# A change to a kernel

A Trainium2 kernel in raw Bass. Each change is traced through the code before it is run; then its result is given, and at the end why.

## The inputs

From the reference program:

~~~python
kernel_name = 'mk_conv_seq_d1_conv_nchw256_6c61c6'
~~~

The reference program's inputs, by name, type and shape:

~~~text
x: float32 [8, 256, 96, 96]
L0_conv_qkv_w: float32 [768, 256]
L0_conv_qkv_b: float32 [768]
L0_conv_proj_w: float32 [256, 256]
L0_conv_proj_b: float32 [256]
L0_conv_lpe_w: float32 [256, 1, 3, 3]
L0_conv_lpe_b: float32 [256]
L0_conv_lpe_scale: float32 [1]
L0_conv_rpb_table: float32 [529, 8]
L0_conv_ec_w: float32 [1, 1, 3, 3]
L0_conv_bn1_g: float32 [1]
L0_conv_bn1_b: float32 [1]
L0_conv_nl_w: float32 [1, 1]
L0_conv_nl_b: float32 [1]
L0_conv_fr_w: float32 [256, 256, 1, 1]
L0_conv_bn2_g: float32 [256]
L0_conv_bn2_b: float32 [256]
~~~

## The kernel

This version passes the check below. Parts that the changes do not touch are left out, as marked.

~~~python
import math
from contextlib import ExitStack
import numpy as np
import concourse.bass as bass
from concourse import mybir
from concourse.alu_op_type import AluOpType as ALU
ACT = mybir.ActivationFunctionType
AX = mybir.AxisListType
F32 = mybir.dt.float32
U32 = mybir.dt.uint32
C, H, W = 256, 96, 96
HEADS, WS, HD = 8, 12, 32
L = WS * WS
HL = L // 2
CT = C // 128
HG = 4
LC = 5
QN = 2 * L + 16
NS = H // WS
NP = W // (2 * WS)
NT = NP * 4
SW = WS * W
SCALE = HD ** -0.5
# ... lines 24 to 27 left out
def shape_constants():
# ... lines 29 to 33 left out
    rowsum = dct.sum(1)
    shifts = np.zeros((96, 3, 96))
    for d in range(3):
# ... lines 37 to 52 stand in the diff
def build(nc, a, out, B):
    NSTRIP = B * NS
    yscr = nc.dram_tensor("y_scratch", [B, C, HW], F32, kind="Internal").ap()
    bscr = nc.dram_tensor("bias_scratch", [L, HEADS, L], F32, kind="Internal").ap()
    x = a["x"]
    with ExitStack() as ctx:
        def sb(name, shape):
            return ctx.enter_context(nc.sbuf_tensor(name, shape, F32))
        def sem(name):
            return ctx.enter_context(nc.semaphore(name))
        wqkv = sb("wqkv", [128, CT, 3 * C])
        wproj = sb("wproj", [128, CT, C])
        negbias = sb("negbias", [128, CT, LC, L])
# ... lines 66 to 72 stand in the diff
        pb = sb("pb", [96, C])
        lw = sb("lw", [128, CT, 9])
        lb = sb("lb", [128, CT])
        mask = sb("mask", [96, B, 96])
# ... lines 77 to 79 left out
        tick = sb("tick", [128, 4])
        AH = sb("AH", [128, C * 96])
        xs = [sb(f"xs{i}", [128, CT, WS + 2, W]) for i in range(2)]
        WORKN = 18056
        work = sb("work", [128, WORKN])
        used = {}
        def carve(phase, *shape):
            n = int(np.prod(shape))
            at = used.get(phase, 0)
            used[phase] = at + n
            assert at + n <= WORKN, (phase, at + n)
            v = work[:, at:at + n]
            names = "abcd"[:len(shape)]
# ... lines 93 to 108 stand in the diff
        mrow = carve("a", WS)
        rowt = [carve("a", C) for _ in range(2)]
        wfr = carve("f", CT, C)
# ... lines 112 to 118 left out
        def upper(i):
            at = 128 * 96 + i * CT * 384
# ... lines 121 to 144 left out
        ones96 = carve("n", 96)
        NB1 = AH[0:96, 0:128 * 96].rearrange("p (k c) -> p k c", c=128)
        NF = AH[:, 128 * 96:128 * 96 + 96 * 96].rearrange("p (k l) -> p k l", l=96)
# ... lines 148 to 164 stand in the diff
        n_x = [sem(f"n_x{i}") for i in range(8)]
        f_in = [sem(f"f_in{i}") for i in range(8)]
# ... lines 167 to 173 stand in the diff
            values = [v if isinstance(v, int) else eng.snap(v) for _, v in waits]
            for value in values:
                eng.compute_val(value)
            eng.wait_ge(S["consts_in"], 16 * NCONST)
            for (which, _), value in zip(waits, values):
                eng.wait_ge(which, value)
# ... lines 180 to 196 stand in the diff
            for dst, src in (
# ... lines 198 to 204 stand in the diff
                (lb[:], a["lpe_b"]),
                (bn2[:, 0, :], a["bn2_g"]),
                (bn2[:, 1, :], a["bn2_b"]),
                (shift[0:96], a["c_shift"].rearrange("p (a b) -> p a b", a=3)),
            ):
                sy.dma_start(dst, src).then_inc(S["consts_in"], 16)
# ... lines 211 to 226 left out
            def load_strip(b, s, par, where):
                xi = x[bass.ds(b, 1)].rearrange("b (t p) h w -> p (b t) h w", p=128)
                rows = [(0, s * WS - 1, 1), (1, s * WS, WS), (WS + 1, s * WS + WS, 1)]
                for at, r0, n in rows:
                    if (where == "top" and at == 0) or (where == "bottom" and at == WS + 1):
                        src = a["c_zero"].rearrange("p (t h w) -> p t h w", t=CT, h=1)
                        n = 1
                    else:
                        src = xi[:, :, bass.ds(r0, n), :]
# ... lines 236 to 242 stand in the diff
            def image(b, last):
                with sy.Fori(1, NS // 2 - 1) as i:
# ... lines 245 to 289 left out
        def _(g):
            g.memset(negbias[:], 0.0).then_inc(S["setup_pool"], 1)
            g.memset(emap, 0.0).then_inc(S["setup_pool"], 1)
# ... lines 293 to 299 stand in the diff
                wait_apart(g, (S["n_erow"], u + 1))
                for j in range(4):
                    g.dma_start(emt[24 * j:24 * j + 24, :], erows[32 * j:32 * j + 1, :]
                                .rearrange("p (k l) -> p k l", l=96)).then_inc(S["n_emt"], 16)
# ... lines 304 to 315 left out
            g.wait_ge(S["bias_rows"], 16 * L)
            for j in range(HG):
                g.dma_start(negbias[:, :, j, :], bscr[0:128, j:j + HG + 1:HG, :]).then_inc(S["bias_in"], 16)
                g.dma_start(negbias[32 * j:32 * j + L - 128, :, HG, :],
                            bscr[128:L, j:j + HG + 1:HG, :]).then_inc(S["bias_in"], 16)
            if both < B * CT:
                with g.Fori(both, B * CT) as u:
# ... lines 323 to 329 stand in the diff
                        if p == NP:
                            wait_apart(g, (S[f"xs_in{1 - par}"], (n + par) * 24 + 48))
                        if p >= 2:
                            wait_apart(g, (S["piece"], (n * NP + p - 2) * NPC + 6))
                        for ct in range(CT):
                            last = g.tensor_copy(
                                xw[p % 2][:, ct, 0:2 * L].rearrange("p (v h w) -> p v h w", v=2, w=WS),
# ... lines 337 to 350 stand in the diff
                                        rden[t % 4].unsqueeze(2).broadcast_to([128, LC, L - 128]),
                                        ALU.mult).then_inc(S["norm_done"], 1)
                        g.tensor_tensor(sp[t % 4][:, :, L - 128:L], sp[t % 4][:, :, L - 128:L],
                                        rden[t % 4].unsqueeze(2).broadcast_to([128, LC, 128]),
                                        ALU.mult).then_inc(S["norm_done"], 1)
                    if first:
                        wait_apart(g, (S["xs_in0"], n * 24 + 48))
                        windows(0)
                        windows(1)
                        for i in range(2):
                            g.memset(q_sb[i][:, :, 2 * L:QN], 0.0).then_inc(S["q_pad"], 1)
# ... lines 362 to 380 stand in the diff
                with g.Fori(0, NCH // 2) as i:
                    for par in range(2):
# ... lines 383 to 394 left out
            for k in range(8):
                g.wait_ge(f_out[k], 16 * B)
# ... lines 397 to 413 stand in the diff
                               ACT.Copy).then_inc(S["m_cmap"], 1)
            act.wait_ge(S["m_sqrt_in"], 1)
            act.activation(sc[0:96, 12:13], sc[0:96, 11:12], ACT.Sqrt).then_inc(S["m_sqrt"], 1)
            act.wait_ge(S["m_ab"], 1)
            for b in range(B):
                act.activation(le[0:96, b, :], cmap[0:96, b, :], ACT.Relu, bias=sc[0:96, 14:15],
                               scale=sc[0:96, 13:14], accum_out=accb[0:96, b:b + 1]).then_inc(S["m_le"], 1)
            act.wait_ge(S["m_pool"], 1)
            act.activation(ngb[0:96], ps[0:96, 4, 0:B], ACT.Sigmoid, bias=sc[0:96, 3:4],
                           scale=sc[0:96, 16:17]).then_inc(S["m_ng"], 1)
            act.wait_ge(S["m_le"], B)
# ... lines 425 to 445 stand in the diff
                            o = act.activation(v_sb[p % 2][:, k - 4], ps[:, psM, 0:C + CT * HD], ACT.Copy)
                        o.then_inc(S["piece_out"], 1)
                    def exps(t):
                        for c in range(LC):
                            act.wait_ge(S["sb_ready"], n * 80 + LC * t + c + 1)
                            o = act.activation(sp[t % 4][:, c, :], sp[t % 4][:, c, :], ACT.Exp, scale=-1.0,
# ... lines 452 to 466 stand in the diff
                        for i in range(4):
                            piece_out(i)
                        exps(0)
# ... lines 470 to 492 stand in the diff
                act.wait_ge(S["image_done"], b * 4 + 4)
                def b1_out(q, par):
# ... lines 495 to 532 left out
            with act.Fori(0, B) as b:
                for k in range(8):
                    act.wait_ge(f_in[k], b * 16 + 16)
                    act.activation(fb[k], fb[k], ACT.Gelu, scale=bn2s[:, 4, k // 4:k // 4 + 1],
                                   bias=bn2s[:, 5, k // 4:k // 4 + 1]).then_inc(f_gelu[k], 1)
        @block.vector
        def _(v):
# ... lines 540 to 545 stand in the diff
                    base = u * 8
                    for kk in range(24):
                        v.wait_ge(S["n_f"], u * 24 + kk + 1)
                        v.tensor_reduce(mm[:, 0, kk:kk + 1], NF[:, 4 * kk:4 * kk + 4, :], AX.XY, ALU.max)
                        last = v.tensor_reduce(mm[:, 1, kk:kk + 1], NF[:, 4 * kk:4 * kk + 4, :], AX.XY, ALU.min)
                    last.then_inc(S["n_chain"], 1)
                    v.wait_ge(S["n_chain"], base + 1)
                    v.tensor_reduce(mx[:, 0:1], mm[:, 0, :], AX.X, ALU.max).then_inc(S["n_chain"], 1)
                    v.tensor_reduce(mx[:, 1:2], mm[:, 1, :], AX.X, ALU.min).then_inc(S["n_chain"], 1)
                    v.wait_ge(S["n_chain"], base + 2)
                    v.tensor_scalar(mx[:, 2:3], mx[:, 0:1], 1e-6, None, ALU.add).then_inc(S["n_chain"], 1)
                    v.wait_ge(S["n_chain"], base + 4)
                    v.reciprocal(mx[:, 2:3], mx[:, 2:3]).then_inc(S["n_chain"], 1)
                    v.wait_ge(S["n_chain"], base + 5)
                    v.tensor_copy(rrep, mx[:, 2:3].broadcast_to([128, 32])).then_inc(S["n_r"], 1)
                    v.wait_ge(S["n_e"], u + 1)
                    v.tensor_copy(mx[:, 3:4], ps[:, 7, 511:512]).then_inc(S["n_chain"], 1)
                    v.wait_ge(S["n_chain"], base + 6)
                    v.tensor_scalar(erows[:], ps[:, 3:8, :].rearrange("p n k -> p (n k)")[:, 0:2304], mx[:, 3:4], None,
# ... lines 565 to 571 stand in the diff
                    else:
                        v.wait_ge(S["n_chain"], base - 1)
                        v.tensor_tensor(eb, eb, emt, ALU.add).then_inc(S["n_chain"], 1)
                    v.wait_ge(S["n_chain"], base + 7)
                    v.tensor_copy(mx[:, 0:1], mx[:, 2:3]).then_inc(S["n_chain"], 1)
                    v.wait_ge(S["n_chain"], base + 8)
# ... lines 578 to 583 left out
            v.tensor_scalar(esum[:], esum[:], 1.0 / C, None, ALU.mult).then_inc(S["n_ec"], 1)
# ... lines 585 to 615 left out
            v.tensor_tensor(mask[:], le[0:96], ngb[0:96].unsqueeze(2).broadcast_to([96, B, 96]),
                            ALU.mult).then_inc(S["m_done"], 1)
            v.wait_ge(S["bias_in"], 16 * NBIAS)
            v.tensor_scalar(negbias[:], negbias[:], -1.0, None, ALU.mult).then_inc(S["setup_vec"], 1)
# ... lines 620 to 631 stand in the diff
                                out=sp[t % 4][:, c, :], in0=psS[c],
                                in1=negbias[:, t % 2, c, :], scale=1.0, scalar=BIG, op0=ALU.add, op1=ALU.min,
                                accum_out=mn[t % 4][:, c:c + 1]).then_inc(S["sb_ready"], 1)
                    def recip(t):
# ... lines 636 to 691 stand in the diff
                    v.wait_ge(S["f2"], b * NCH + q + 1)
                    v.tensor_copy(msb[par][0:96], ps[0:96, 2 + par, 384:388])
# ... lines 694 to 731 left out
                for ct in range(CT):
                    dst = agg[:, ct, bass.ds(b, 1), :].rearrange("p b s -> p (b s)")
# ... lines 734 to 755 left out
        def _(pe):
            def mmul(o, l, r, start=True, stop=True):
# ... lines 758 to 765 stand in the diff
                    if q >= 3:
                        pe.wait_ge(S["n_b1"], u * 32 + q - 2)
                    for i in range(4):
# ... lines 769 to 785 stand in the diff
                        mmul(ps[32 * j:32 * j + 32, 3 + n, 0:w], rrep, flat[:, 2304 * j + 512 * n:2304 * j + 512 * n + w])
# ... lines 787 to 792 stand in the diff
                                           eye[0:96, 0:96])
            last.then_inc(S["n_et"], 1)
# ... lines 795 to 802 left out
            mmul(ps[0:96, 2, 0:1], ones96[0:96], sc[0:96, 7:8]).then_inc(S["m_mean"], 1)
            pe.wait_ge(S["m_var_in"], 1)
            mmul(ps[0:96, 3, 0:1], ones96[0:96], sc[0:96, 10:11]).then_inc(S["m_var"], 1)
            pe.wait_ge(S["m_le"], B)
            mmul(ps[0:96, 4, 0:B], ones96[0:96], accb[0:96]).then_inc(S["m_pool"], 1)
# ... lines 808 to 814 stand in the diff
                        if k == 0:
                            pe.wait_ge(S["xw_ready"], n * NP + p + 1)
                        if i:
# ... lines 818 to 825 stand in the diff
                            for kt in range(CT):
                                mmul(ps[:, psM, 0:C], xp[:, kt, t0 + L - 128:t0 + L], wqkv[:, kt, 2 * C:3 * C],
                                     start=kt == 0, stop=kt == CT - 1)
                            for kt in range(CT):
                                wv = wqkv[:, kt, 2 * C:3 * C].rearrange("p (g j d) -> p g j d", g=CT, j=HG)
                                for j in range(HG):
# ... lines 832 to 914 stand in the diff
                def f1(q):
                    if q >= 2:
# ... lines 917 to 986 left out
def kernel(**inputs):
# ... lines 988 to 990 left out
    B = arrays["x"].shape[0]
# ... lines 992 to 998 left out
~~~

## The check

Each version is built for the chip and then run in the instruction-level simulator with its race detector on. The run must end, and the outputs must be finite and agree with the reference within bounds. A version can fail by a data race, a semaphore race, a deadlock, NaN or inf, wrong values, a read of memory that it has not written, or a refusal by the build. The simulator fills memory that was never written with NaN and refuses most reads of bytes that still belong to an earlier tile.

## Change 1, to the kernel above

~~~diff
--- before.py
+++ after.py
@@ -37,16 +37,12 @@
         for y in range(96):
             if 0 <= y + d - 1 < 96:
                 shifts[y + d - 1, d, y] = 1
-    blocks = np.zeros((128, HG, 32))
-    for j in range(HG):
-        blocks[32 * j:32 * j + 32, j] = 1
     f = lambda a: np.ascontiguousarray(a, np.float32)
     return {
         "c_dct": f(np.concatenate([dct, rowsum[:, None]], 1)),
         "c_mean": f(np.repeat(rowsum[:, None] / (96 * 96), 96, 1)),
         "c_inv": f(inv),
         "c_shift": f(shifts.reshape(96, 288)),
-        "c_block": f(blocks.reshape(128, 128)),
         "c_eye": f(np.eye(128)),
         "c_zero": f(np.zeros((128, CT * W))),
     }
@@ -66,7 +62,6 @@
         dct = sb("dct", [96, 97])
         meanm = sb("meanm", [96, 96])
         inv = sb("inv", [96, 96])
-        block1 = sb("block1", [128, HG, 32])
         eye = sb("eye", [128, 128])
         qb = sb("qb", [128, 6])
         nqb = sb("nqb", [128, CT])
@@ -93,16 +88,18 @@
             return v if len(shape) == 1 else v.rearrange(
                 f"p ({' '.join(names)}) -> p {' '.join(names)}", **dict(zip(names[1:], shape[1:])))
         A = AH[0:96, :].rearrange("p (c h) -> p c h", h=96)
-        xw = [carve("a", CT, 2 * L) for _ in range(2)]
+        xwin = carve("a", 2, CT, 2 * L)
+        xw = [xwin[:, i] for i in range(2)]
         q_sb = [carve("a", CT, QN) for _ in range(2)]
         k_sb = [carve("a", CT, 2 * L) for _ in range(2)]
         v_sb = [carve("a", 2, C + CT * HD) for _ in range(2)]
-        qbd = [carve("a", HG, 32) for _ in range(2)]
         sp = [carve("a", LC, L) for _ in range(4)]
         pt = [carve("a", HG + 1, L) for _ in range(2)]
         rest = [carve("a", LC, 32) for _ in range(4)]
-        ostrip = carve("a", CT, WS, W)
-        lpe = carve("a", CT, WS, W)
+        ostrip = [carve("a", CT, WS, W) for _ in range(2)]
+        HS = WS // 2
+        lpe = [carve("a", CT, HS, W) for _ in range(2)]
+        lpe_end = xwin.rearrange("p i t n -> p (i t n)").rearrange("p (t h w) -> p t h w", t=CT, h=HS)
         mn = [carve("a", LC) for _ in range(4)]
         den = [carve("a", LC) for _ in range(4)]
         rden = [carve("a", LC) for _ in range(4)]
@@ -148,17 +145,18 @@
         ps = ctx.enter_context(nc.psum_tensor("ps", [128, 8, 512], F32))
         psS = [ps[:, c % HG, L * (c // HG):L * (c // HG) + L] for c in range(LC)]
         psT = ps[:, 4, :].rearrange("p (h q) -> p h q", h=HG)
+        psRow = 3
         psTL = ps[:, 5, 0:128]
         psTR = ps[:, 5, 128:128 + L]
         psO = ps[:, 6, 0:L]
         psM = 7
         S = {n: sem(n) for n in (
             "consts_in taps_in setup_vec setup_pool bias_rows bias_in "
-            "n_st1 n_b1 n_st2 n_f n_chain n_r n_e n_free n_erow n_emt n_et n_ec "
+            "n_st1 n_b1 n_st2 n_f n_chain n_r n_e n_erow n_emt n_et n_ec "
             "m_band m_conv m_cmap m_chain m_mean_in m_mean m_var_in m_var m_sqrt_in m_sqrt m_ab m_le m_pool "
             "m_ng m_sig m_done "
-            "wfr_in q_pad xs_in0 xs_in1 xw_ready piece piece_out qbd_ready scores sb_ready exp_done rden_ready norm_done "
-            "ptrans pt_a pt_d av o_out lpe_step row_ps row_mask a_row mrow_ready image_done "
+            "wfr_in q_pad xs_in0 xs_in1 xw_ready piece piece_out scores sb_ready exp_done rden_ready norm_done "
+            "ptrans prest pt_a pt_d av o_out lpe_step row_ps row_mask a_row mrow_ready image_done "
             "f1 b1_ready f2 abs_ready tg_ready gate_ready g_ready i1 h_ready xc_in0 xc_in1 zps z_ready yps y_ready "
             "stat y_out0 y_out1 agg_step "
             "bnf_step bnf_sqrt_in bnf_sqrt bnf_ready").split()}
@@ -167,7 +165,7 @@
         f_gelu = [sem(f"f_gelu{i}") for i in range(8)]
         f_out = [sem(f"f_out{i}") for i in range(8)]
         fb = [AH[:, 2304 * i:2304 * (i + 1)] for i in range(8)]
-        NCONST, NTAPS, NBIAS = 14, 6, 2 * HG
+        NCONST, NTAPS, NBIAS = 13, 6, 2 * HG
         def bc(v, n):
             return v.rearrange("(a n) -> a n", a=1).broadcast_to([n, v.shape[0]])
         def wait_apart(eng, *waits):
@@ -180,17 +178,24 @@
         NPC = 6
         def pieces_at(t, last):
             p, k = (t + 1) // 4 + 1, (t + 1) % 4
-            return [] if last and p >= NP else [NPC * p + i for i in ((0, 1), (2, 3), (4,), (5,))[k]]
+            return [] if last and p >= NP else [NPC * p + i for i in ((0,), (1, 2), (3,), (4, 5))[k]]
+        def row_at(t):
+            return t - 2 if 2 <= t < 8 else t - 4 if t >= 10 else None
+        def rows_before(t):
+            return sum(row_at(i) is not None for i in range(t))
+        def taps_at(t, head, last):
+            share = lambda i, n: list(range(18 * i // n, 18 * (i + 1) // n))
+            if t < 8:
+                return [] if head else [(1, k) for k in share(t, 8)]
+            if not last:
+                return [(0, k) for k in share(t - 8, 8)]
+            return [(0, k) for k in share(t - 8, 5)] if t < 13 else [(1, k) for k in share(t - 13, 3)]
         def each_strip(eng, strip):
-            with eng.Fori(0, NS - 1) as s:
-                strip(s, False)
-            strip(NS - 1, True)
-        def each_strip_by_parity(eng, strip):
+            strip(0, 0, head=True)
             with eng.Fori(0, NS // 2 - 1) as i:
-                strip(i * 2, 0, False)
-                strip(i * 2 + 1, 1, False)
-            strip(NS - 2, 0, False)
-            strip(NS - 1, 1, True)
+                strip(i * 2 + 1, 1)
+                strip(i * 2 + 2, 0)
+            strip(NS - 1, 1, last=True)
         block = ctx.enter_context(nc.Block())
         @block.sync
         def _(sy):
@@ -198,7 +203,7 @@
                 (wqkv[:], a["wqkvT"].rearrange("(t p) n -> p t n", p=128)),
                 (wproj[:], a["wprojT"].rearrange("(t p) n -> p t n", p=128)),
                 (dct[:], a["c_dct"]), (meanm[:], a["c_mean"]), (inv[:], a["c_inv"]),
-                (block1[:].rearrange("p a b -> p (a b)"), a["c_block"]), (eye[:], a["c_eye"]),
+                (eye[:], a["c_eye"]),
                 (qb[:], a["qkv_b"]),
                 (pb[:], bc(a["proj_b"], 96)),
                 (lw[:], a["lpe_w"].rearrange("(t p) n -> p t n", p=128)),
@@ -236,7 +241,7 @@
                     sy.dma_start(xs[par][:, :, at:at + n, :], src).then_inc(S[f"xs_in{par}"], 16)
             def after_strip(b, s):
                 n = b * NS + s
-                wait_apart(sy, (S["xw_ready"], n * NP - NP), (S["lpe_step"], n * 18 - 18))
+                wait_apart(sy, (S["xw_ready"], n * NP - NP), (S["lpe_step"], n * 36 - 36))
             load_strip(0, 0, 0, "top")
             load_strip(0, 1, 1, "inner")
             sy.wait_ge(S["m_done"], 1)
@@ -293,7 +298,6 @@
             g.memset(ones, 1.0).then_inc(S["setup_pool"], 1)
             g.memset(ones96[0:96], 1.0 / 96).then_inc(S["setup_pool"], 1)
             g.memset(tick[:, 3:4], 0.0).then_inc(S["setup_pool"], 1)
-            g.memset(tick[:, 0:1], 0.0).then_inc(S["n_free"], 1)
             g.wait_ge(S["setup_pool"], 5)
             tab = a["rpb_rev"]
             def sum_rows(u):
@@ -323,7 +327,7 @@
                     sum_rows(u)
             g.wait_ge(S["m_done"], 1)
             with g.Fori(0, B) as b:
-                def strip(s, par, last, first=False):
+                def strip(s, par, head=False, last=False, first=False):
                     n = b * NS + s
                     def windows(p):
                         src = xs[par if p < NP else 1 - par]
@@ -337,14 +341,6 @@
                                 src[:, ct, 1:WS + 1, 2 * WS * (p % NP):2 * WS * (p % NP + 1)]
                                 .rearrange("p h (v w) -> p v h w", v=2))
                         last.then_inc(S["xw_ready"], 1)
-                    def block_diagonal(t):
-                        p, v, hg = t // 4, t // 2 % 2, t % 2
-                        g.wait_ge(S["piece_out"], (n * NP + p) * NPC + hg + 1)
-                        if t >= 2:
-                            g.wait_ge(S["scores"], n * NT + t - 1)
-                        q = q_sb[p % 2][:, hg, L * v + 128:L * v + 160]
-                        g.tensor_tensor(qbd[t % 2], q.unsqueeze(1).broadcast_to([128, HG, 32]), block1[:],
-                                        ALU.mult).then_inc(S["qbd_ready"], 1)
                     def normalise(t):
                         g.wait_ge(S["rden_ready"], n * NT + t + 1)
                         g.tensor_tensor(rest[t % 4][:, :, 0:L - 128], sp[t % 4][:, :, 0:L - 128],
@@ -362,19 +358,15 @@
                         for i in range(4):
                             g.memset(rest[i], 0.0).then_inc(S["q_pad"], 1)
                         wait_apart(g, (S["q_pad"], b * 6 + 6))
-                        for t in range(4):
-                            block_diagonal(t)
                         normalise(0)
                         return
                     for t in range(NT):
-                        if t % 4 == 1 and not (last and t // 4 + 2 >= NP):
-                            windows(t // 4 + 2)
-                        if not (last and t + 4 >= NT):
-                            block_diagonal(t + 4)
                         if not (last and t + 1 >= NT):
                             normalise(t + 1)
-                strip(0, 0, False, first=True)
-                each_strip_by_parity(g, strip)
+                        if t % 4 == 2 and not (last and t // 4 + 2 >= NP):
+                            windows(t // 4 + 2)
+                strip(0, 0, first=True)
+                each_strip(g, strip)
                 g.wait_ge(S["norm_done"], (b * (NS * NT) + NS * NT) * 2)
                 g.tensor_tensor(tick[:, 0:1], tick[:, 3:4], tick[:, 3:4], ALU.add).then_inc(S["image_done"], 1)
                 wait_apart(g, (S["image_done"], b * 4 + 4))
@@ -397,17 +389,25 @@
         @block.scalar
         def _(act):
             act.wait_ge(S["consts_in"], 16 * NCONST)
-            with act.Fori(0, B * CT) as u:
+            def b1_half(u):
                 for q in range(32):
                     act.wait_ge(S["n_st1"], u * 32 + q + 1)
                     act.activation(NB1[:, :, 4 * q:4 * q + 4],
                                    ps[0:96, q % 3, 0:384].rearrange("p (c k) -> p k c", k=96),
                                    ACT.Copy).then_inc(S["n_b1"], 1)
+            def freq_half(u, first=False):
                 for kk in range(24):
                     act.wait_ge(S["n_st2"], u * 24 + kk + 1)
+                    if kk == 0 and not first:
+                        act.wait_ge(S["n_e"], u)
                     act.activation(NF[:, 4 * kk:4 * kk + 4, :],
                                    ps[:, 3 + kk % 4, 0:384].rearrange("p (c k) -> p c k", k=96),
                                    ACT.Abs).then_inc(S["n_f"], 1)
+            b1_half(0)
+            freq_half(0, first=True)
+            with act.Fori(1, B * CT) as u:
+                b1_half(u)
+                freq_half(u)
             act.wait_ge(S["m_conv"], 1)
             for b in range(B):
                 act.activation(cmap[0:96, b, :], ps[0:96, b // 4, 96 * (b % 4):96 * (b % 4) + 96],
@@ -425,21 +425,21 @@
             act.activation(le[0:96], le[0:96], ACT.Sigmoid, scale=-1.0, bias=1.0).then_inc(S["m_sig"], 1)
             act.wait_ge(S["m_done"], 1)
             with act.Fori(0, B) as b:
-                def strip(s, last, first=False):
+                def strip(s, par, head=False, last=False, first=False):
                     n = b * NS + s
                     def piece_out(i):
                         p, k = i // NPC, i % NPC
                         act.wait_ge(S["piece"], n * (NP * NPC) + i + 1)
-                        if k < 2:
+                        hg = k // 2
+                        if k < 4:
                             if p >= 2:
                                 act.wait_ge(S["scores"], n * NT + 4 * (p - 1))
-                            o = act.activation(q_sb[p % 2][:, k, 0:2 * L], ps[:, psM, 0:2 * L], ACT.Identity,
-                                               bias=nqb[:, k:k + 1], scale=-SCALE)
-                        elif k < 4:
-                            if p >= 2:
-                                act.wait_ge(S["scores"], n * NT + 4 * (p - 1))
-                            o = act.activation(k_sb[p % 2][:, k - 2, :], ps[:, psM, 0:2 * L], ACT.Identity,
-                                               bias=qb[:, k:k + 1])
+                        if k in (0, 2):
+                            o = act.activation(q_sb[p % 2][:, hg, 0:2 * L], ps[:, psM, 0:2 * L], ACT.Identity,
+                                               bias=nqb[:, hg:hg + 1], scale=-SCALE)
+                        elif k in (1, 3):
+                            o = act.activation(k_sb[p % 2][:, hg, :], ps[:, psM, 0:2 * L], ACT.Identity,
+                                               bias=qb[:, 2 + hg:3 + hg])
                         else:
                             if p >= 2:
                                 act.wait_ge(S["av"], n * NT + 4 * (p - 1))
@@ -452,15 +452,16 @@
                                                bias=mn[t % 4][:, c:c + 1], accum_out=den[t % 4][:, c:c + 1])
                         o.then_inc(S["exp_done"], 1)
                     def pt_out(t):
-                        act.wait_ge(S["ptrans"], n * 2 * NT + 2 * t + 2)
+                        act.wait_ge(S["ptrans"], n * NT + t + 1)
                         if t >= 2:
                             act.wait_ge(S["av"], n * NT + t - 1)
                         act.activation(pt[t % 2][:, 0:HG, 0:128], psT, ACT.Copy).then_inc(S["pt_a"], 1)
                     def o_out(t):
-                        p, v, hg = t // 4, t // 2 % 2, t % 2
+                        at, side = (t, par) if t >= 0 else (t + NT, 1 - par)
+                        p, v, hg = at // 4, at // 2 % 2, at % 2
                         w0 = 2 * WS * p + WS * v
                         act.wait_ge(S["av"], n * NT + t + 1)
-                        act.activation(ostrip[:, hg, :, w0:w0 + WS],
+                        act.activation(ostrip[side][:, hg, :, w0:w0 + WS],
                                        psO.rearrange("p (h w) -> p h w", w=WS), ACT.Identity,
                                        bias=qb[:, 4 + hg:5 + hg]).then_inc(S["o_out"], 1)
                     if first:
@@ -470,23 +471,23 @@
                         for i in range(4, 6):
                             piece_out(i)
                         exps(1)
-                        for i in range(6, 8):
-                            piece_out(i)
+                        piece_out(6)
                         return
                     for t in range(NT):
-                        if t >= 2:
+                        if not (head and t < 2):
                             o_out(t - 2)
                         if not (last and t + 2 >= NT):
                             exps(t + 2)
                         made = pieces_at(t, last)
-                        for i in made[:-1]:
+                        for i in made[:1]:
                             piece_out(i)
                         pt_out(t)
-                        for i in made[-1:]:
+                        for i in made[1:]:
                             piece_out(i)
-                    o_out(NT - 2)
-                    o_out(NT - 1)
-                strip(0, False, first=True)
+                    if last:
+                        o_out(NT - 2)
+                        o_out(NT - 1)
+                strip(0, 0, first=True)
                 each_strip(act, strip)
                 act.wait_ge(S["o_out"], b * (NS * NT) + NS * NT)
                 act.activation(tick[:, 1:2], tick[:, 3:4], ACT.Copy).then_inc(S["image_done"], 1)
@@ -540,6 +541,7 @@
             v.wait_ge(S["consts_in"], 16 * NCONST)
             v.tensor_scalar(nqb[:], qb[:, 0:CT], -SCALE, None, ALU.mult).then_inc(S["setup_vec"], 1)
             v.wait_ge(S["setup_pool"], 5)
+            v.tensor_copy(tick[:, 2:3], tick[:, 3:4]).then_inc(S["a_row"], 1)
             with v.Fori(0, B) as b:
                 for ct in range(CT):
                     u = b * CT + ct
@@ -565,7 +567,6 @@
                                     ALU.subtract).then_inc(S["n_erow"], 1)
                     v.wait_ge(S["n_emt"], u * 64 + 64)
                     v.wait_ge(S["n_erow"], u + 1)
-                    v.tensor_copy(tick[:, 2:3], tick[:, 3:4]).then_inc(S["n_free"], 1)
                     eb = esum[:, bass.ds(b, 1), :].rearrange("p b l -> p (b l)")
                     if ct == 0:
                         v.tensor_copy(eb, emt).then_inc(S["n_chain"], 1)
@@ -620,12 +621,12 @@
             v.wait_ge(S["setup_vec"], 2)
             v.wait_ge(S["m_done"], 1)
             with v.Fori(0, B) as b:
-                def strip(s, par, last, first=False):
+                def strip(s, par, head=False, last=False, first=False):
                     n = b * NS + s
                     def scores_out(t):
                         waits = [(S["scores"], n * NT + t + 1)]
                         if t >= 4:
-                            waits.append((S["ptrans"], n * (2 * NT) + 2 * (t - 3)))
+                            waits.append((S["ptrans"], n * NT + t - 3))
                         wait_apart(v, *waits)
                         for c in range(LC):
                             v.tensor_tensor_reduce(
@@ -636,56 +637,85 @@
                         v.wait_ge(S["exp_done"], n * NT + t + 1)
                         v.reciprocal(rden[t % 4], den[t % 4]).then_inc(S["rden_ready"], 1)
                     def pt_out(t):
-                        v.wait_ge(S["ptrans"], n * 2 * NT + 2 * t + 1)
-                        if t >= 2:
+                        v.wait_ge(S["prest"], n * NT + t + 1)
+                        if not head or t >= 2:
                             v.wait_ge(S["av"], n * NT + t - 1)
                         v.tensor_copy(pt[t % 2][:, 0:HG, 128:L], psTL.rearrange("p (h q) -> p h q", h=HG)
                                       [:, :, 0:L - 128]).then_inc(S["pt_d"], 1)
                         v.tensor_copy(pt[t % 2][:, HG, :], psTR).then_inc(S["pt_d"], 1)
                     taps_order = [4, 0, 1, 2, 3, 5, 6, 7, 8]
-                    def lpe_step(k):
+                    def lpe_step(half, k):
+                        m, side = (n, par) if half == 0 or last_half else (n - 1, 1 - par)
+                        dst = lpe_end if last_half else lpe[half]
                         ct, tap = k % 2, taps_order[k // 2]
                         dy, dx = tap // 3, tap % 3
-                        if k == 0:
+                        y0 = HS * half
+                        if k == 0 and half == 0:
                             v.wait_ge(S[f"xs_in{par}"], (n - par) * 24 + 48)
+                        if k == 0 and last_half:
+                            v.wait_ge(S["piece"], (n * NP + NP) * NPC)
                         if tap == 4:
-                            v.tensor_scalar(lpe[:, ct], xs[par][:, ct, 1:WS + 1, :], lw[:, ct, 4:5], lb[:, ct:ct + 1],
-                                            ALU.mult, ALU.add).then_inc(S["lpe_step"], 1)
+                            v.tensor_scalar(dst[:, ct], xs[side][:, ct, y0 + 1:y0 + 1 + HS, :], lw[:, ct, 4:5],
+                                            lb[:, ct:ct + 1], ALU.mult, ALU.add).then_inc(S["lpe_step"], 1)
                             return
-                        v.wait_ge(S["lpe_step"], n * 18 + k - 1)
+                        v.wait_ge(S["lpe_step"], m * 36 + (18 * half + k - 1))
                         w0, w1 = max(0, 1 - dx), min(W, W + 1 - dx)
-                        v.scalar_tensor_tensor(lpe[:, ct, :, w0:w1], xs[par][:, ct, dy:dy + WS, w0 + dx - 1:w1 + dx - 1],
-                                               lw[:, ct, tap:tap + 1], lpe[:, ct, :, w0:w1],
+                        v.scalar_tensor_tensor(dst[:, ct, :, w0:w1],
+                                               xs[side][:, ct, y0 + dy:y0 + dy + HS, w0 + dx - 1:w1 + dx - 1],
+                                               lw[:, ct, tap:tap + 1], dst[:, ct, :, w0:w1],
                                                ALU.mult, ALU.add).then_inc(S["lpe_step"], 1)
+                    def row_masked(m, r, bank):
+                        v.wait_ge(S["row_ps"], m * WS + r + 1)
+                        if r == 0:
+                            v.wait_ge(S["mrow_ready"], m + 1)
+                        v.scalar_tensor_tensor(rowt[r % 2][0:96], ps[0:96, bank, C:2 * C], mrow[0:96, r:r + 1], pb[:],
+                                               ALU.mult, ALU.add).then_inc(S["row_mask"], 1)
+                    def row_added(m, r, bank, y):
+                        v.wait_ge(S["row_mask"], m * WS + r + 1)
+                        v.tensor_tensor(A[:, :, bass.ds(y, 1)].rearrange("p c h -> p (c h)"), ps[0:96, bank, 0:C],
+                                        rowt[r % 2][0:96], ALU.add).then_inc(S["a_row"], 1)
+                    def mask_rows(y):
+                        v.tensor_copy(mrow[0:96], mask[:, bass.ds(b, 1), bass.ds(y, WS)]
+                                      .rearrange("p b h -> p (b h)")).then_inc(S["mrow_ready"], 1)
+                    last_half = False
                     if first:
                         for t in range(3):
                             scores_out(t)
                         recip(0)
                         recip(1)
                         return
-                    v.tensor_copy(mrow[0:96], mask[:, bass.ds(b, 1), bass.ds(s * WS, WS)]
-                                  .rearrange("p b h -> p (b h)")).then_inc(S["mrow_ready"], 1)
                     for t in range(NT):
+                        if t == 0 and not head:
+                            mask_rows(s * WS - WS)
+                        if not (head and t == 0):
+                            pt_out(t - 1)
                         if not (last and t + 3 >= NT):
                             scores_out(t + 3)
+                        steps = taps_at(t, head, last)
+                        last_half = last and t >= 13
+                        r = None if head else row_at(t)
+                        for half, k in steps[:1]:
+                            lpe_step(half, k)
+                        if r is not None:
+                            row_masked(n - 1, r, psRow)
+                        for half, k in steps[1:2]:
+                            lpe_step(half, k)
+                        if r is not None:
+                            row_added(n - 1, r, psRow, s * WS - WS + r)
                         if not (last and t + 2 >= NT):
                             recip(t + 2)
-                        pt_out(t)
-                        for k in range(18 * t // (NT - 1), 18 * (t + 1) // (NT - 1)):
-                            if k < 18:
-                                lpe_step(k)
-                    v.wait_ge(S["mrow_ready"], n + 1)
-                    for r in range(WS):
-                        v.wait_ge(S["row_ps"], n * WS + r + 1)
-                        rp = ps[0:96, r % 4, :]
-                        v.scalar_tensor_tensor(rowt[r % 2][0:96], rp[:, C:2 * C], mrow[0:96, r:r + 1], pb[:],
-                                               ALU.mult, ALU.add).then_inc(S["row_mask"], 1)
-                        v.wait_ge(S["row_mask"], n * WS + r + 1)
-                        v.tensor_tensor(A[:, :, bass.ds(s * WS + r, 1)].rearrange("p c h -> p (c h)"), rp[:, 0:C],
-                                        rowt[r % 2][0:96], ALU.add).then_inc(S["a_row"], 1)
-                    v.wait_ge(S["a_row"], n * WS + WS)
-                strip(0, 0, False, first=True)
-                each_strip_by_parity(v, strip)
+                        for half, k in steps[2:]:
+                            lpe_step(half, k)
+                    if last:
+                        pt_out(NT - 1)
+                        v.wait_ge(S["a_row"], n * WS + 1)
+                        mask_rows(s * WS)
+                        for r in range(WS):
+                            row_masked(n, r, r % 4)
+                            row_added(n, r, r % 4, s * WS + r)
+                        v.wait_ge(S["a_row"], n * WS + WS + 1)
+                strip(0, 0, first=True)
+                each_strip(v, strip)
                 v.tensor_copy(tick[:, 2:3], tick[:, 3:4]).then_inc(S["image_done"], 1)
                 v.wait_ge(S["image_done"], b * 4 + 4)
                 def centre(q, par):
@@ -758,8 +788,11 @@
                 return nc.tensor.matmul(o, l, r, start=start, stop=stop)
             pe.wait_ge(S["consts_in"], 16 * NCONST)
             pe.wait_ge(S["setup_pool"], 5)
-            with pe.Fori(0, B * CT) as u:
+            flat = NF.rearrange("p k l -> p (k l)")
+            def first_step(u, before=None):
                 for q in range(32):
+                    if q == 24 and before is not None:
+                        energy(before)
                     g = q // 4
                     if q % 4 == 0:
                         pe.wait_ge(n_x[g], u * 16 + 16)
@@ -769,17 +802,19 @@
                         last = mmul(ps[0:96, q % 3, 96 * i:96 * i + 96], xg[g][0:96, 4 * (q % 4) + i, :],
                                     dct[:, 0:96])
                     last.then_inc(S["n_st1"], 1)
+            def second_step(u, first=False):
                 pe.wait_ge(S["n_b1"], u * 32 + 32)
-                pe.wait_ge(S["n_free"], u + 1)
+                if not first:
+                    pe.wait_ge(S["n_erow"], u)
                 for kk in range(24):
                     if kk >= 4:
                         pe.wait_ge(S["n_f"], u * 24 + kk - 3)
                     for i in range(4):
                         last = mmul(ps[:, 3 + kk % 4, 96 * i:96 * i + 96], NB1[:, 4 * kk + i, :], dct[:, 0:96])
                     last.then_inc(S["n_st2"], 1)
+            def energy(u):
                 pe.wait_ge(S["n_f"], u * 24 + 24)
                 pe.wait_ge(S["n_r"], u + 1)
-                flat = NF.rearrange("p k l -> p (k l)")
                 for n in range(5):
                     w = min(512, 2304 - 512 * n)
                     for j in range(4):
@@ -787,6 +822,13 @@
                 for j in range(4):
                     last = mmul(ps[32 * j:32 * j + 32, 7, 511:512], rrep, mx[:, 1:2])
                 last.then_inc(S["n_e"], 1)
+            first_step(0)
+            second_step(0, first=True)
+            with pe.Fori(1, B * CT) as u:
+                pe.wait_ge(S["n_b1"], u * 32)
+                first_step(u, u - 1)
+                second_step(u)
+            energy(B * CT - 1)
             pe.wait_ge(S["n_ec"], 1)
             for b in range(B):
                 last = nc.tensor.transpose(ps[0:96, 4 + b // 4, 96 * (b % 4):96 * (b % 4) + 96], esum[:, b, :],
@@ -808,7 +850,7 @@
             pe.wait_ge(S["m_done"], 1)
             pe.wait_ge(S["setup_vec"], 2)
             with pe.Fori(0, B) as b:
-                def strip(s, last, first=False):
+                def strip(s, par, head=False, last=False, first=False):
                     n = b * NS + s
                     def piece(i):
                         p, k = i // NPC, i % NPC
@@ -818,8 +860,9 @@
                             pe.wait_ge(S["piece_out"], n * (NP * NPC) + i)
                         xp = xw[p % 2]
                         if k < 4:
+                            at = 128 * (2 * (k % 2) + k // 2)
                             for kt in range(CT):
-                                last = mmul(ps[:, psM, 0:2 * L], wqkv[:, kt, 128 * k:128 * k + 128], xp[:, kt, :],
+                                last = mmul(ps[:, psM, 0:2 * L], wqkv[:, kt, at:at + 128], xp[:, kt, :],
                                             start=kt == 0, stop=kt == CT - 1)
                         else:
                             t0 = L * (k - 4)
@@ -832,83 +875,117 @@
                                     last = mmul(ps[32 * j:32 * j + 32, psM, C:C + CT * HD], xp[:, kt, t0:t0 + 32],
                                                 wv[:, :, j, :], start=kt == 0, stop=kt == CT - 1)
                         last.then_inc(S["piece"], 1)
-                    def score(t):
+                    def few_scores(t):
                         p, v, hg = t // 4, t // 2 % 2, t % 2
-                        pe.wait_ge(S["qbd_ready"], n * NT + t + 1)
-                        pe.wait_ge(S["piece_out"], (n * NP + p) * NPC + 3 + hg)
+                        pe.wait_ge(S["piece_out"], (n * NP + p) * NPC + 2 * hg + 2)
                         if t >= 1:
                             pe.wait_ge(S["sb_ready"], n * 80 + LC * t)
+                        pe.wait_ge(S["setup_vec"], 2)
                         for j in range(HG):
-                            mmul(psS[j], q_sb[p % 2][32 * j:32 * j + 32, hg, L * v:L * v + 128],
+                            mmul(psS[HG][32 * j:32 * j + 32],
+                                 q_sb[p % 2][32 * j:32 * j + 32, hg, L * v + 128:L * v + 160],
                                  k_sb[p % 2][32 * j:32 * j + 32, hg, L * v:L * v + L])
-                        mmul(psS[HG], qbd[t % 2].rearrange("p j i -> p (j i)"),
-                             k_sb[p % 2][:, hg, L * v:L * v + L]).then_inc(S["scores"], 1)
+                    def score(t, rows=None):
+                        p, v, hg = t // 4, t // 2 % 2, t % 2
+                        for j in range(HG):
+                            if j == psRow and rows is not None:
+                                pe.wait_ge(S["a_row"], rows)
+                            last = mmul(psS[j], q_sb[p % 2][32 * j:32 * j + 32, hg, L * v:L * v + 128],
+                                        k_sb[p % 2][32 * j:32 * j + 32, hg, L * v:L * v + L])
+                        last.then_inc(S["scores"], 1)
                     def transposes(t):
                         pe.wait_ge(S["norm_done"], n * 2 * NT + 2 * t + 2)
-                        if t >= 1:
+                        if not head or t >= 1:
+                            pe.wait_ge(S["pt_a"], n * NT + t)
                             pe.wait_ge(S["pt_d"], n * 2 * NT + 2 * t)
                         nc.tensor.transpose(psTL, sp[t % 4][:, HG, L - 128:L], eye[:])
                         nc.tensor.transpose(psTR[:, 0:128], rest[t % 4][:, 0:HG].rearrange("p h k -> p (h k)"), eye[:])
                         for j in range(HG):
+                            last = nc.tensor.transpose(psT[:, j, :], sp[t % 4][:, j, L - 128:L], eye[:])
+                        last.then_inc(S["ptrans"], 1)
+                    def few_transposes(t):
+                        for j in range(HG):
                             last = mmul(psTR[32 * j:32 * j + 32, 128:L], rest[t % 4][32 * j:32 * j + 32, HG],
                                         eye[32 * j:32 * j + 32, 32 * j:32 * j + L - 128])
-                        last.then_inc(S["ptrans"], 1)
-                        if t >= 1:
-                            pe.wait_ge(S["pt_a"], n * NT + t)
-                        for j in range(HG):
-                            last = nc.tensor.transpose(psT[:, j, :], sp[t % 4][:, j, L - 128:L], eye[:])
-                        last.then_inc(S["ptrans"], 1)
-                    def attend(t):
-                        p, v, hg = t // 4, t // 2 % 2, t % 2
+                        last.then_inc(S["prest"], 1)
+                    def attend_few(t):
+                        at = t % NT
+                        p, v, hg = at // 4, at // 2 % 2, at % 2
                         pe.wait_ge(S["pt_a"], n * NT + t + 1)
                         pe.wait_ge(S["pt_d"], n * 2 * NT + 2 * t + 2)
-                        pe.wait_ge(S["piece_out"], (n * NP + p) * NPC + 5 + v)
-                        if t >= 1:
+                        pe.wait_ge(S["piece_out"], (n * NP + t // 4) * NPC + 5 + v)
+                        if not head or t >= 1:
                             pe.wait_ge(S["o_out"], n * NT + t)
+                        pe.wait_ge(S["setup_vec"], 2)
+                        for j in range(HG):
+                            few = slice(32 * j, 32 * j + L - 128)
+                            mmul(psO[32 * j:32 * j + 32], v_sb[p % 2][few, v, C + HD * hg:C + HD * hg + HD],
+                                 pt[t % 2][few, HG, :], start=True, stop=False)
+                    def attend(t):
+                        at = t % NT
+                        p, v, hg = at // 4, at // 2 % 2, at % 2
                         for j in range(HG):
                             ch = 128 * hg + 32 * j
-                            mmul(psO[32 * j:32 * j + 32], v_sb[p % 2][:, v, ch:ch + 32], pt[t % 2][:, j, :],
-                                 start=True, stop=False)
-                        for j in range(HG):
-                            few = slice(32 * j, 32 * j + L - 128)
-                            last = mmul(psO[32 * j:32 * j + 32], v_sb[p % 2][few, v, C + HD * hg:C + HD * hg + HD],
-                                        pt[t % 2][few, HG, :], start=False, stop=True)
+                            last = mmul(psO[32 * j:32 * j + 32], v_sb[p % 2][:, v, ch:ch + 32], pt[t % 2][:, j, :],
+                                        start=False, stop=True)
                         last.then_inc(S["av"], 1)
+                    def row(m, r, bank, side, ends=False):
+                        if r == 0:
+                            pe.wait_ge(S["o_out"], m * NT + NT)
+                        if r % HS == 0:
+                            pe.wait_ge(S["lpe_step"], m * 36 + 18 * (r // HS) + 18)
+                        src = lpe[r // HS] if r < HS or not ends else lpe_end
+                        for ct in range(CT):
+                            nc.tensor.transpose(ps[0:96, bank, C + 128 * ct:C + 128 * ct + 128], src[:, ct, r % HS, :],
+                                                eye[:])
+                        for ct in range(CT):
+                            last = mmul(ps[0:96, bank, 0:C], ostrip[side][:, ct, r, :], wproj[:, ct, :],
+                                        start=ct == 0, stop=ct == CT - 1)
+                        last.then_inc(S["row_ps"], 1)
                     if first:
+                        pe.wait_ge(S["q_pad"], b * 6 + 6)
                         for i in range(4):
                             piece(i)
                         for t in range(3):
+                            few_scores(t)
                             score(t)
-                        for i in range(4, 8):
+                        for i in range(4, 7):
                             piece(i)
+                        few_scores(3)
                         return
                     for t in range(NT):
                         if not (last and t + 3 >= NT):
-                            score(t + 3)
+                            score(t + 3, None if head else (n - 1) * WS + rows_before(t) + 1)
                         made = pieces_at(t, last)
-                        for i in made[:-1]:
+                        for i in made[:1]:
                             piece(i)
                         transposes(t)
-                        for i in made[-1:]:
+                        r = None if head else row_at(t)
+                        if r is not None:
+                            if not (last and t + 3 >= NT):
+                                pe.wait_ge(S["sb_ready"], n * 80 + LC * (t + 3) + psRow + 1)
+                            pe.wait_ge(S["a_row"], (n - 1) * WS + r + 1)
+                            row(n - 1, r, psRow, 1 - par)
+                        for i in made[1:]:
                             piece(i)
-                        if t >= 1:
+                        few_transposes(t)
+                        if not (head and t == 0):
+                            attend_few(t - 1)
+                        if not (last and t + 4 >= NT):
+                            few_scores(t + 4)
+                        if not (head and t == 0):
                             attend(t - 1)
-                    attend(NT - 1)
-                    if not last:
-                        pe.wait_ge(S["sb_ready"], n * 80 + LC * (NT + 3))
-                    pe.wait_ge(S["o_out"], n * NT + NT)
-                    pe.wait_ge(S["lpe_step"], n * 18 + 18)
-                    for r in range(WS):
-                        if r >= 4:
-                            pe.wait_ge(S["a_row"], n * WS + r - 3)
-                        for ct in range(CT):
-                            nc.tensor.transpose(ps[0:96, r % 4, C + 128 * ct:C + 128 * ct + 128], lpe[:, ct, r, :], eye[:])
-                        for ct in range(CT):
-                            last = mmul(ps[0:96, r % 4, 0:C], ostrip[:, ct, r, :], wproj[:, ct, :],
-                                        start=ct == 0, stop=ct == CT - 1)
-                        last.then_inc(S["row_ps"], 1)
-                    pe.wait_ge(S["a_row"], n * WS + WS)
-                strip(0, False, first=True)
+                    if last:
+                        attend_few(NT - 1)
+                        attend(NT - 1)
+                        for r in range(WS):
+                            if r < 4:
+                                pe.wait_ge(S["a_row"], n * WS + 1)
+                            else:
+                                pe.wait_ge(S["a_row"], n * WS + r - 2)
+                            row(n, r, r % 4, par, ends=True)
+                        pe.wait_ge(S["a_row"], n * WS + WS + 1)
+                strip(0, 0, first=True)
                 each_strip(pe, strip)
                 mmul(ps[0:96, psM, 0:1], eye[:, 0:96], eye[:, 0:1]).then_inc(S["image_done"], 1)
                 pe.wait_ge(S["image_done"], b * 4 + 4)
~~~

### Trace

1. The diff, in order.
   - `blocks`, `c_block` and `block1` go; `NCONST` drops from 14 to 13.
   - `carve("a", ...)`: `xw` becomes views of `xwin`, `qbd` goes, `ostrip` has two copies, `lpe` becomes two half strips, and `lpe_end` aliases `xwin`.
   - Semaphores: `n_free` and `qbd_ready` go, `prest` comes, and `a_row` gets one extra increment.
   - `pieces_at`, `row_at`, `taps_at` and `each_strip` set a new schedule (head, pairs, last).
   - Sync waits for 36 taps a strip. Pool loses `block_diagonal` and moves `windows`.
   - Scalar reorders pieces, defers `o_out`, and splits setup into `b1_half` and `freq_half`.
   - Vector defers `pt_out` and interleaves taps and rows. PE defers `energy`, splits scores, transposes and attention, and puts rows in bank 3.

2. Space, phase "a" in floats: 1152 + 1216 + 1152 + 1280 + 2880 + 1440 + 640 + 4608 + 2304 + 60 + 12 + 512 = 17256. `WORKN` is 18056, so it fits. `lpe_end` needs 2·6·96 = 1152, exactly `xwin`. One DMA left the constant list, which matches 13.

3. Setup: can `energy(u-1)` at q = 24 of `first_step(u)` meet a stale or busy buffer? It waits `n_f` (u-1)·24+24 and `n_r` u, so Scalar has drained banks 3 to 6 and Vector has made `rrep`. Scalar overwrites NF only after `n_e` u. `second_step(u)` waits `n_erow` u before rewriting banks 3 to 6, so Vector's energy read is over. Banks 0 to 2 are covered by `n_b1` u·32 at the loop top. For u = 1 Scalar does `b1_half(1)` without needing `n_e`, so PE reaches q = 24; no cycle. `energy(B*CT - 1)` closes the count.

4. Pieces: the prologue makes 0 to 6. Then t=0 makes 7,8; t=1: 9; t=2: 10,11; t=3: 12; t=10: 22,23; t=11: 24; t=15: 30, the next strip's 6. The weight column `128 * (2 * (k % 2) + k // 2)` gives 0, 256, 128, 384, in line with Scalar's q,k,q,k outputs. `few_scores(4)` at t=0 needs `piece_out` 8, through piece 7, issued in that iteration. `few_scores(16)` at t=12 needs piece 25, made there.

5. Can a piece overwrite q or k still in use? With p >= 2 Scalar waits `scores` 4(p-1), and the small scores precede that increment. For p = 1 in a later strip, piece 7 has no such wait, but `exps(2)` before it needs tile 2's scores, later on PE than the previous strip's tile 15. For v pieces 10,11 at t=2, `o_out(0)` waits on `av` first. Closed.

6. Score banks: `few_scores(t+4)` waits `sb_ready` n·80+5(t+4), so all of tile t+3 has left bank 0 and the others. Its operand columns end at 144+160 = 304 = QN; the pad is covered by `q_pad` b·6+6. The 32-row outputs fill the four quadrants of `psS[4]`.

7. Small scores use row tile 32j in bank 0, and in the prologue `score(t)` follows with row tile 0 over all quadrants of bank 0. Could those meet? The Trainium skill says different row tiles may not write one bank and quadrant at once. Steady iterations put K=128 `attend` between them; the prologue and head t=0 do not. Matmuls start and complete in program order, but that page's warning covers overlapping streams. This stays a doubt on silicon; whether the simulator flags it is not shown.

8. Row bank 3: `row(n-1, r, psRow)` waits `sb_ready` n·80+5(t+3)+4, so tile t+3's c=3 read is finished; c=4 is in bank 0. The following `score` waits `a_row` (n-1)·12+rows_before(t)+1 before j=3. Strip 1: t=0 wants 1, supplied by the start-up copy; t=2 issues row 0; t=3 wants 2, given by `row_added`. `row_at` gives rows 0..5 at t=2..7 and 6..11 at t=10..15. At t=13..15 of the last strip the `sb_ready` wait is absent, but t=12 already waited for tile 15's c=3.

9. Taps: strip n runs half 0 at t=8..15, and the next strip runs half 1 at t<8. Counts are m·36+18 and m·36+36, matching `row`. `lpe[0]` is rewritten at t=8 after Vector waited row 5 at t=7; `lpe[1]` at t=0 after row 11 at t=15. In each step, `18 * half + k - 1` demands step k-2. The last strip does half 0 in five iterations and half 1 at t=13..15, six steps each.

10. `lpe_end` over `xwin`: who still reads it? Piece 23 ends at t=10, and Vector waits `piece` (n·4+4)·6. Pool's `windows` at t=10 and 14 are skipped in the last strip. `image_done` guards the next image.

11. Strip loads: slot reuse for strip n+1 needs `lpe_step` 36n, reached at t=7 of strip n. Pool's window 4 at t=10 waits for that load. Vector t≤7 does not depend on it, so no cycle.

12. Transposes: `transposes(t)` waits `pt_a` and `pt_d` of t-1; Vector does `pt_out(t-1)` first in iteration t, after `prest`. Vector's bank 5 read is thus separated from PE. `row` needs `norm_done` t, from `recip(t)` two iterations earlier. At t=2 row 0 needs `o_out` of tile 15, done by Scalar at t=1.

13. Attention: `attend_few` opens each quadrant of bank 6 with start=True over all 144 columns after `o_out` t. `attend` adds with start=False, and only other banks are written between. For t=-1, `t // 4` is -1 and v is 1, so the wait is n·24+0. `pt[-1 % 2]` is slot 1, tile 15's. Scalar's `pt_out` at t<2 lacks an `av` wait, but `o_out(t-2)` just before supplies the same value; the head has no earlier reader.

14. `mrow`: strip 1 copies at t=0 with count 1, row 0 of m=0 waits 1; the last strip counts 7, then 8, matching n+1. It is rewritten only after row 11's `row_mask` wait. End rows: r=4 waits n·12+2, row 0 added, so its bank is free. `ostrip[par]` is rewritten by tile 0's `av`, later on PE than strip n-2's rows.

15. Weighing: no count, slot or cycle fails. The riskiest new access is the row written into bank 3 amid scores, closed by the `sb_ready` and `a_row` waits. The remaining doubt is the row tiles of step 7. The forecast is a pass.

Verdict before the run: it passes the check (chance of passing: 77 in 100).

### Result

The version passed the check.

## Why change 1 passed

A near version failed with a data race:

~~~text
RaceCondition: Single-core race (core 0)
READ(work) without proper synchronization with prior op WRITE(work) which is Pool instruction #230, but this READ is only synchronized with Pool instructions through #227.
Prior Instruction I-870 :  PL Memset out=[dt.float32@work_set+1440:[[18056, 128], [304, 2], [1, 16]]] mode=Const constant=0  update:S[q_pad]++1
Current Instruction I-8333 :  PE Matmult wait:S[sb_ready]>=R[PE_tmp_8330] out=[dt.float32@ps_set+144:[[4096, 32], [1, 144]]] in=[dt.float32@work_set+2512:[[18056, 32], [1, 144]], dt.float32@work_set+1424:[[18056, 32], [1, 32]]] start_tensor_calc=True stop_tensor_calc=True tile_size=(32, 32) tile_position=(0, 0) 
~~~

From that version to this one:

~~~diff
--- before.py
+++ after.py
@@ -881,4 +881,5 @@
                         if t >= 1:
                             pe.wait_ge(S["sb_ready"], n * 80 + LC * t)
+                        pe.wait_ge(S["setup_vec"], 2)
                         for j in range(HG):
                             mmul(psS[HG][32 * j:32 * j + 32],
@@ -916,4 +917,5 @@
                         if not head or t >= 1:
                             pe.wait_ge(S["o_out"], n * NT + t)
+                        pe.wait_ge(S["setup_vec"], 2)
                         for j in range(HG):
                             few = slice(32 * j, 32 * j + L - 128)
@@ -942,4 +944,5 @@
                         last.then_inc(S["row_ps"], 1)
                     if first:
+                        pe.wait_ge(S["q_pad"], b * 6 + 6)
                         for i in range(4):
                             piece(i)
~~~

The easiest place to break is the zero pad of `q_sb`, columns 288 to 303. Pool writes it with `g.memset(q_sb[i][:, :, 2 * L:QN], 0.0)`. For v=1, `few_scores` reads `L * v + 128:L * v + 160`, columns 272 to 303.

In the old code, PE's `score` first waited on `qbd_ready`. Pool raised it in `block_diagonal`, after `wait_apart(g, (S["q_pad"], b * 6 + 6))`, and that ordered the pad. The change removes that block, and PE now reads `q_sb` itself. Its other waits there do not reach the memset: `piece_out` follows Scalar's columns 0 to 287, and `sb_ready` follows Vector's reads of the scores. `xw_ready` reaches back to Pool's window copies, issued before the memsets.

The new `pe.wait_ge(S["q_pad"], b * 6 + 6)` closes this: two pad and four `rest` memsets per image make six.

The near version lacks it. Its message names the memset at `work`+1440 (1152+288) and a matmul reading 32 columns from 1424 (1152+144+128), with keys at 2512: tile 2, head row 0, in the prologue. PE was synchronized through Pool #227, while the memset is #230.

The two `setup_vec` waits also differ, but PE already waited for 2 before the loop, so they add no order against Pool. Their purpose is not shown. The deciding rule, that a read needs synchronization reaching the write, comes from the message.

The trace in hindsight. The forecast was right. Step 6 decided it: "the pad is covered by `q_pad` b·6+6", with 144+160 = 304 recounted. It did not follow the removed `qbd_ready`, which had carried that order before, and step 15 ranked bank 3 as riskiest instead. Step 11 rests on left-out calls of `after_strip`. The pass supports the bank 3, tap and piece waits under the race detector. Step 7's doubt about row tiles sharing bank 0 is not settled for the chip; not run there.

To carry over. When a change deletes an intermediate buffer and its semaphore, and the consumer now reads the source directly, check every writer of the columns read, padding memsets included, for a wait that reaches it.
